# Expert output bias b2: loaded to all partitions, split into fp16 parts and written by ScalarE into the down-projection PSUM banks in place of a bias matmul

A Trainium2 kernel in raw Bass, reviewed for correctness before it was run.

## The reference

~~~python
import numpy as np
import jax
import jax.numpy as jnp
def _softmax(x, axis=-1):
    return jax.nn.softmax(x, axis=axis)
def _gelu(x):
    return jax.nn.gelu(x, approximate=True)
def _silu(x):
    return jax.nn.silu(x)
def _sigmoid(x):
    return jax.nn.sigmoid(x)
def _layernorm(x, axis=-1, eps=1e-05):
    m = jnp.mean(x, axis=axis, keepdims=True)
    v = jnp.var(x, axis=axis, keepdims=True)
    return (x - m) / jnp.sqrt(v + eps)
def _scatter_add(tgt, idx, src, axis=0):
    return tgt.at[idx].add(src)
def _segment_sum(src, seg, n):
    return jax.ops.segment_sum(src, seg, n)
kernel_name = 'mk_seq_preln_d1_jaxref_r8_15c86d'
def setup_inputs(seed: int=0):
    np.random.seed(seed)
    _w = jnp.asarray
    def _L0_attn_setup():
        import jax, jax.numpy as jnp
        import numpy as np
        DIM = 128
        DIM_INNER = 192
        BATCH = 4
        SEQ = 512
        def log_g(x):
            return jnp.where(x >= 0, jnp.log(jax.nn.relu(x) + 0.5), -jax.nn.softplus(-x))
        def associative_scan_log(log_coeffs, log_values):
            a_star = jnp.cumsum(log_coeffs, axis=1)
            log_h0_plus_b = jax.lax.cumlogsumexp(log_values - a_star, axis=1)
            return a_star + log_h0_plus_b
        def _reference_tuple_inner(x, W_hg, b_hg, W_out, b_out, h0):
            seq_len = x.shape[1]
            hg = jnp.einsum('bsd,ed->bse', x, W_hg) + b_hg
            hidden, gate = jnp.split(hg, 2, axis=-1)
            log_coeffs = -jax.nn.softplus(gate)
            log_z = -jax.nn.softplus(-gate)
            log_values = log_z + log_g(hidden)
            prev_log_hidden = jnp.broadcast_to(log_g(h0)[None, None, :], (x.shape[0], 1, h0.shape[0]))
            log_values = jnp.concatenate([prev_log_hidden, log_values], axis=1)
            log_coeffs = jnp.pad(log_coeffs, ((0, 0), (1, 0), (0, 0)))
            log_out = associative_scan_log(log_coeffs, log_values)
            out = jnp.exp(log_out[:, -seq_len:])
            next_hidden = out[:, -1:]
            next_log_hidden = log_out[:, -1:]
            y = jnp.einsum('bsd,ed->bse', out, W_out) + b_out
            return (y, next_hidden, next_log_hidden)
        key = jax.random.key(seed)
        ks = jax.random.split(key, 6)
        s_in = 1.0 / np.sqrt(DIM)
        s_out = 1.0 / np.sqrt(DIM_INNER)
        return {'x': jax.random.normal(ks[0], (BATCH, SEQ, DIM), jnp.float32), 'W_hg': jax.random.normal(ks[1], (2 * DIM_INNER, DIM), jnp.float32) * s_in, 'b_hg': jnp.zeros((2 * DIM_INNER,), jnp.float32), 'W_out': jax.random.normal(ks[2], (DIM, DIM_INNER), jnp.float32) * s_out, 'b_out': jnp.zeros((DIM,), jnp.float32), 'h0': jax.random.normal(ks[3], (DIM_INNER,), jnp.float32)}
    _L0_attn_in = _L0_attn_setup()
    def _L0_ffn_setup():
        import jax, jax.numpy as jnp
        import numpy as np
        B, S, D, H, E, F, K = (2, 128, 128, 16, 8, 512, 2)
        EPS = 1e-05
        def _layernorm(x, g, b):
            mu = jnp.mean(x, axis=-1, keepdims=True)
            var = jnp.mean(jnp.square(x - mu), axis=-1, keepdims=True)
            return (x - mu) * jax.lax.rsqrt(var + EPS) * g + b
        key = jax.random.key(seed)
        ks = jax.random.split(key, 12)
        w = lambda k, shape: jax.random.normal(k, shape, dtype=jnp.float32) * 0.02
        return {'x': jax.random.normal(ks[0], (B, S, D), dtype=jnp.float32), 'ln1_g': jnp.ones((D,), jnp.float32), 'ln1_b': jnp.zeros((D,), jnp.float32), 'ln2_g': jnp.ones((D,), jnp.float32), 'ln2_b': jnp.zeros((D,), jnp.float32), 'Wq': w(ks[1], (D, D)), 'Wk': w(ks[2], (D, D)), 'Wv': w(ks[3], (D, D)), 'Wo': w(ks[4], (D, D)), 'Wg': w(ks[5], (D, E)), 'W1': w(ks[6], (E, D, F)), 'b1': jnp.zeros((E, F), jnp.float32), 'W2': w(ks[7], (E, F, D)), 'b2': jnp.zeros((E, D), jnp.float32)}
    _L0_ffn_in = _L0_ffn_setup()
    _d = {'L0_attn_x': _L0_attn_in['x'], 'L0_attn_W_hg': _L0_attn_in['W_hg'], 'L0_attn_b_hg': _L0_attn_in['b_hg'], 'L0_attn_W_out': _L0_attn_in['W_out'], 'L0_attn_b_out': _L0_attn_in['b_out'], 'L0_attn_h0': _L0_attn_in['h0'], 'L0_ffn_ln1_g': _L0_ffn_in['ln1_g'], 'L0_ffn_ln1_b': _L0_ffn_in['ln1_b'], 'L0_ffn_ln2_g': _L0_ffn_in['ln2_g'], 'L0_ffn_ln2_b': _L0_ffn_in['ln2_b'], 'L0_ffn_Wq': _L0_ffn_in['Wq'], 'L0_ffn_Wk': _L0_ffn_in['Wk'], 'L0_ffn_Wv': _L0_ffn_in['Wv'], 'L0_ffn_Wo': _L0_ffn_in['Wo'], 'L0_ffn_Wg': _L0_ffn_in['Wg'], 'L0_ffn_W1': _L0_ffn_in['W1'], 'L0_ffn_b1': _L0_ffn_in['b1'], 'L0_ffn_W2': _L0_ffn_in['W2'], 'L0_ffn_b2': _L0_ffn_in['b2']}
    _x0 = _d['L0_attn_x']
    _d['L0_attn_x'] = jax.random.normal(jax.random.fold_in(jax.random.key(seed), 1), (32, 256, 128), dtype=_x0.dtype)
    del _x0
    return _d
def reference(L0_attn_x, L0_attn_W_hg, L0_attn_b_hg, L0_attn_W_out, L0_attn_b_out, L0_attn_h0, L0_ffn_ln1_g, L0_ffn_ln1_b, L0_ffn_ln2_g, L0_ffn_ln2_b, L0_ffn_Wq, L0_ffn_Wk, L0_ffn_Wv, L0_ffn_Wo, L0_ffn_Wg, L0_ffn_W1, L0_ffn_b1, L0_ffn_W2, L0_ffn_b2):
    def _L0_attn_ref(x, W_hg, b_hg, W_out, b_out, h0):
        import jax, jax.numpy as jnp
        import numpy as np
        DIM = 128
        DIM_INNER = 192
        BATCH = 4
        SEQ = 512
        def log_g(x):
            return jnp.where(x >= 0, jnp.log(jax.nn.relu(x) + 0.5), -jax.nn.softplus(-x))
        def associative_scan_log(log_coeffs, log_values):
            a_star = jnp.cumsum(log_coeffs, axis=1)
            log_h0_plus_b = jax.lax.cumlogsumexp(log_values - a_star, axis=1)
            return a_star + log_h0_plus_b
        def _reference_tuple_inner(x, W_hg, b_hg, W_out, b_out, h0):
            seq_len = x.shape[1]
            hg = jnp.einsum('bsd,ed->bse', x, W_hg) + b_hg
            hidden, gate = jnp.split(hg, 2, axis=-1)
            log_coeffs = -jax.nn.softplus(gate)
            log_z = -jax.nn.softplus(-gate)
            log_values = log_z + log_g(hidden)
            prev_log_hidden = jnp.broadcast_to(log_g(h0)[None, None, :], (x.shape[0], 1, h0.shape[0]))
            log_values = jnp.concatenate([prev_log_hidden, log_values], axis=1)
            log_coeffs = jnp.pad(log_coeffs, ((0, 0), (1, 0), (0, 0)))
            log_out = associative_scan_log(log_coeffs, log_values)
            out = jnp.exp(log_out[:, -seq_len:])
            next_hidden = out[:, -1:]
            next_log_hidden = log_out[:, -1:]
            y = jnp.einsum('bsd,ed->bse', out, W_out) + b_out
            return (y, next_hidden, next_log_hidden)
        return _reference_tuple_inner(x, W_hg, b_hg, W_out, b_out, h0)[0]
    def _L0_ffn_ref(x, ln1_g, ln1_b, ln2_g, ln2_b, Wq, Wk, Wv, Wo, Wg, W1, b1, W2, b2):
        import jax, jax.numpy as jnp
        import numpy as np
        B, S, D, H, E, F, K = (2, 128, 128, 16, 8, 512, 2)
        EPS = 1e-05
        def _layernorm(x, g, b):
            mu = jnp.mean(x, axis=-1, keepdims=True)
            var = jnp.mean(jnp.square(x - mu), axis=-1, keepdims=True)
            return (x - mu) * jax.lax.rsqrt(var + EPS) * g + b
        Bb, Ss, Dd = x.shape
        Dh = Dd // H
        h = _layernorm(x, ln1_g, ln1_b)
        q = (h @ Wq).reshape(Bb, Ss, H, Dh)
        k = (h @ Wk).reshape(Bb, Ss, H, Dh)
        v = (h @ Wv).reshape(Bb, Ss, H, Dh)
        scores = jnp.einsum('bqhd,bkhd->bhqk', q, k) / jnp.sqrt(jnp.float32(Dh))
        attn = jax.nn.softmax(scores, axis=-1)
        ctx = jnp.einsum('bhqk,bkhd->bqhd', attn, v).reshape(Bb, Ss, Dd)
        x = x + ctx @ Wo
        m = _layernorm(x, ln2_g, ln2_b)
        xt = m.reshape(-1, Dd)
        T = xt.shape[0]
        probs = jax.nn.softmax(xt @ Wg, axis=-1)
        wts, idx = jax.lax.top_k(probs, K)
        wts = wts / jnp.sum(wts, axis=-1, keepdims=True)
        h1 = jax.nn.gelu(jnp.einsum('td,edf->etf', xt, W1) + b1[:, None, :])
        ye = jnp.einsum('etf,efd->etd', h1, W2) + b2[:, None, :]
        sel = ye[idx, jnp.arange(T)[:, None], :]
        moe_out = jnp.sum(wts[..., None] * sel, axis=1).reshape(Bb, Ss, Dd)
        return x + moe_out
    x = L0_attn_x
    x = x + _L0_attn_ref(_layernorm(x, axis=-1), L0_attn_W_hg, L0_attn_b_hg, L0_attn_W_out, L0_attn_b_out, L0_attn_h0)
    x = x + _L0_ffn_ref(_layernorm(x, axis=-1), L0_ffn_ln1_g, L0_ffn_ln1_b, L0_ffn_ln2_g, L0_ffn_ln2_b, L0_ffn_Wq, L0_ffn_Wk, L0_ffn_Wv, L0_ffn_Wo, L0_ffn_Wg, L0_ffn_W1, L0_ffn_b1, L0_ffn_W2, L0_ffn_b2)
    return x
_drawn_inputs = setup_inputs
def setup_inputs(seed=0):
    import zlib
    import numpy as np
    out = dict(_drawn_inputs(seed))
    spreads = {'L0_attn_b_hg': (0.0, 0.1),
     'L0_attn_b_out': (0.0, 0.1),
     'L0_ffn_ln1_g': (1.0, 0.6),
     'L0_ffn_ln1_b': (0.0, 0.8),
     'L0_ffn_ln2_g': (1.0, 0.6),
     'L0_ffn_ln2_b': (0.0, 0.8),
     'L0_ffn_b1': (0.0, 0.8),
     'L0_ffn_b2': (0.0, 0.28)}
    factors = {'L0_attn_h0': 3.165,
     'L0_ffn_Wq': 8.0,
     'L0_ffn_Wk': 8.0,
     'L0_ffn_Wv': 3.4,
     'L0_ffn_Wo': 3.972,
     'L0_ffn_W1': 3.478,
     'L0_ffn_W2': 3.185}
    for name, (base, spread) in spreads.items():
        noise = np.random.default_rng([zlib.crc32(name.encode()), seed]).standard_normal(out[name].shape)
        drawn = base * np.exp(spread * noise) if base else spread * noise
        out[name] = jnp.asarray(drawn.astype(out[name].dtype))
    for name, factor in factors.items():
        out[name] = (out[name] * factor).astype(out[name].dtype)
    return out
~~~

## The kernel before

This version passed the check below.

Parts that the change does not touch are left out, as marked.

~~~python
from contextlib import ExitStack
import numpy as np
import concourse.bass as bass
from concourse import mybir
ALU = mybir.AluOpType
ACT = mybir.ActivationFunctionType
AX = mybir.AxisListType
F32 = mybir.dt.float32
F16 = mybir.dt.float16
I32 = mybir.dt.int32
U32 = mybir.dt.uint32
P = 128
D = 128
NB, SL = 32, 256
T = NB * SL
NT = T // P
NG = NT // 4
NO = NT // 8
DI = 192
HC = DI // 2
HK = 64
NCH = DI // HK
H, DH = 16, 8
NE, F = 8, 512
FC = F // P
BS = 256
# ... lines 27 to 33 left out
NBLK = BLK0[-1]
HN, HBLK = TILE0[1], BLK0[1]
EPS = 1e-5
MUL = 32.0
BIG = 3.0e38
C_ID = 0
C_TRI = C_ID + P
C_KEY = C_TRI + P
C_END = C_KEY + NE
# ... lines 43 to 51 left out
def layer_kernel(nc, x, w_hg, b_hg, w_out, b_out, h0, g1, be1, g2, be2, wq, wk, wv, wo, wg, w1, b1,
                 w2, b2, const, const_sel, const_blk, out):
    x_tok = x.rearrange("b (m p) d -> p (b m) d", p=P)
    out_tok = out.rearrange("b (m p) d -> p (b m) d", p=P)
    xs = nc.dram_tensor("expert_in", (NBLK * BS, 2 * D), F16, kind="Internal").ap()
    ys = nc.dram_tensor("expert_out", (NBLK * BS, D), F32, kind="Internal").ap()
    hl_dram = nc.dram_tensor("qk_parts", (NB, P, 4, SL), F16, kind="Internal").ap()
    ctx = ExitStack()
    with ctx:
        def sb(name, shape, dt=F32):
            return ctx.enter_context(nc.sbuf_tensor(name, shape, dt))
        def sem(name):
            return ctx.enter_context(nc.semaphore(name))
        bank = [ctx.enter_context(nc.psum_tensor(f"bank{k}", [P, 512], F32)) for k in range(8)]
# ... lines 66 to 69 left out
        X = sb("X", [P, NT, D])
        HT = sb("HT", [P, T])
        HTS = HT[:, :].bitcast(F16).rearrange("p (c t) -> p c t", c=2)
        MH = HT[:, :].rearrange("p (n d) -> p n d", d=D)
        V32 = MH
        MHL = HT[:, :].bitcast(F16).rearrange("p (n d) -> p n d", d=2 * D)
        Z = sb("Z", [P, NT, D])
        zflat = Z[:, :, :].rearrange("p n d -> p (n d)")
        mom = sb("mom", [P, 8, 6])
        ssum, sdif, sm2, sq = (sb(n, [P, 8]) for n in ("ssum", "sdif", "sm2", "sq"))
        mean = [sb(f"mean{s}", [P, 8]) for s in range(2)]
        vv, rr, nmr = ([sb(f"{n}{s}", [P, 2, 8]) for s in range(2)] for n in ("vv", "rr", "nmr"))
        mhalf = sb("mhalf", [P, 2, 8])
        xh = [sb(f"xh{s}", [P, 8, D]) for s in range(2)]
        bhg = sb("bhg", [P, 2, NCH])
        bh2 = sb("bh2", [P, 2, NCH])
        h0s = sb("h0s", [P, NCH])
        h0g = sb("h0g", [P, NCH])
        ones16 = sb("ones16", [P, P], F16)
        bqkv = sb("bqkv", [P, 3])
        id16 = sb("id16", [P, P], F16)
        aff = sb("aff", [P, 4])
        wos = sb("wos", [P, D])
        wgs = sb("wgs", [P, NE])
        b1s = sb("b1s", [P, NE * FC])
        b2h = sb("b2h", [P, NE, D], F16)
        wst = [sb(f"wst{s}", [P, F]) for s in range(2)]
        w1h, w1l = (sb(n, [P, NE, F], F16) for n in ("w1h", "w1l"))
        w2p = sb("w2p", [P, NE, FC, 2, D], F16)
        QK = [sb(f"QK{s}", [P, 4, 2, SL], F16) for s in range(4)]
        VA = [sb(f"VA{s}", [P, 16, 64]) for s in range(2)]
        arena = sb("arena", [P, 8640])
        at = [0]
        def view(n, dt=F32):
            words = n if dt == F32 else n // 2
            v = arena[:, at[0]:at[0] + words]
            at[0] += words
            assert at[0] <= 8640
            return v if dt == F32 else v.bitcast(dt)
        at[0] = 6976
        whg = view(2 * 2 * DI, F16).rearrange("p (a c) -> p a c", a=2)
        wout = view(NCH * D).rearrange("p (a d) -> p a d", a=NCH)
        bo16 = view(2 * D, F16).rearrange("p (a d) -> p a d", a=2)
        w3 = view(3 * D).rearrange("p (a d) -> p a d", a=3)
        w3h, w3l = (view(3 * D, F16).rearrange("p (a d) -> p a d", a=3) for _ in range(2))
        at[0] = 0
        def gate_view(k, s):
# ... lines 117 to 120 left out
        bo32 = zflat[:, 6912:6912 + D]
        bo_hi = zflat[:, 7040:7040 + D // 2].bitcast(F16)
        ot = [view(NCH * 512).rearrange("p (c t) -> p c t", c=NCH) for _ in range(2)]
        zero = view(512)
        at[0] = 0
        hl = [view(2 * 4 * SL, F16).rearrange("p (b c t) -> p b c t", b=2, c=4) for _ in range(2)]
        htg = [view(2 * 512, F16).rearrange("p (c t) -> p c t", c=2) for _ in range(2)]
        at[0] = 0
        PT = [view(512) for _ in range(8)]
        CT = view(512).rearrange("p (a t) -> p a t", a=2)
        nmax = [view(2 * H).rearrange("p (t h) -> p t h", t=2) for _ in range(2)]
        nmt = [view(SL, F16)[0:H, :] for _ in range(2)]
        rden = view(2 * H).rearrange("p (t h) -> p t h", t=2)
        CN = view(2 * D).rearrange("p (t d) -> p t d", t=2)
        CNT = view(SL)
        at[0] = 5472
        b2in = view(NE * D).rearrange("p (e d) -> p e d", d=D)
        at[0] = 0
        MT_last = [view(512) for _ in range(2)]
        at[0] = 5472
        MT = view(512)
# ... lines 142 to 148 left out
        blkf = sb("blkf", [1, HBLK])
        blke = sb("blke", [1, NBLK], I32)
        cntn = sb("cntn", [P, NE], I32)
        idx = sb("idx", [P, 2, NT], U32)
        wts = sb("wts", [P, 2, NT])
        at[0] = 0
        XT = [view(2 * BS, F16).rearrange("p (c t) -> p c t", c=2) for _ in range(4)]
        G32 = [view(FC * BS) for _ in range(2)]
        GH, GL = ([QK[s][:, 2 * k:2 * k + 2, :, :].rearrange("p a b t -> p (a b t)") for s in range(4)]
                  for k in range(2))
        YB = [view(2 * D).rearrange("p (h d) -> p h d", h=2) for _ in range(2)]
        at[0] = 0
        gat = [Z, MH]
        ob = [view(4 * D).rearrange("p (n d) -> p n d", n=4) for _ in range(2)]
        cmb = view(4 * D).rearrange("p (n d) -> p n d", n=4)
        const_in = sem("const_in")
        hg_in = sem("hg_in")
        qkv_in = sem("qkv_in")
        bout_in = sem("bout_in")
        params_in = sem("params_in")
        more_in = sem("more_in")
        b2_own = sem("b2_own")
        b2_ready = sem("b2_ready")
        x_in = [sem(f"x_in{k}") for k in range(NO)]
        dve_own = sem("dve_own")
        pool_own = sem("pool_own")
        zero_ready = sem("zero_ready")
        rows_clear = sem("rows_clear")
        ones_ready = sem("ones_ready")
        preset = sem("preset")
        bout_ready = sem("bout_ready")
        whg_ready = sem("whg_ready")
        bias_ready = sem("bias_ready")
        w3_perm = sem("w3_perm")
        w3_ready = sem("w3_ready")
        b3_done = sem("b3_done")
        b3_ready = sem("b3_ready")
        h0_sig = sem("h0_sig")
        norm1 = sem("norm1")
        rs1 = sem("rs1")
        nmr1 = sem("nmr1")
        xh1a = sem("xh1a")
        xh1p = sem("xh1p")
        tp1 = sem("tp1")
# ... lines 193 to 272 left out
        down_done = sem("down_done")
        yb_ready = sem("yb_ready")
        yb_out = [sem(f"yb_out{k}") for k in range(2)]
        gat_in = [sem(f"gat_in{k}") for k in range(1 + GRP0[2] - GRP0[1])]
# ... lines 277 to 281 left out
        NPAR = 24
        ROUTE0 = SEQ0[1] + 4
        LAST = NO - 1
# ... lines 285 to 289 left out
        LEAD = 26
# ... lines 291 to 294 left out
        def octet(buf, j):
            return buf[:, 8 * j:8 * j + 8, :]
        def used(eng, sem_, n):
            if not isinstance(n, int) or n >= 1:
                eng.wait_ge(sem_, n)
        def blocks(eng, first, body, second_part=None):
# ... lines 301 to 309 left out
            for b in range(NBLK - 8, NBLK):
                body(b, b % 4)
        def exists(b):
            return not isinstance(b, int) or 0 <= b < NBLK
        block = ctx.enter_context(nc.Block())
        @block.sync
        def _(sp):
            def load_x(j):
                sp.dma_start(octet(X, j), x_tok[:, 8 * j:8 * j + 8, :]).then_inc(x_in[j], 16)
            def par(dst, src):
                sp.dma_start(dst, src, allow_slow_non_contiguous=True).then_inc(params_in, 16)
            def per_channel(h, col, src):
                for c, lo, hi, u, at_ in ((0, 0, 64, 0, 0), (1, 64, 96, 0, 0), (1, 0, 32, 1, 32), (2, 32, 96, 1, 0)):
                    par(col[64 * h + at_:64 * h + at_ + hi - lo, :, c:c + 1], src[lo:hi, u::2])
            def more(dst, src):
                sp.dma_start(dst, src).then_inc(more_in, 16)
            load_x(0)
            sp.dma_start(cst[:, :], const).then_inc(const_in, 16)
            load_x(1)
            sp.dma_start(whg_in, w_hg).then_inc(hg_in, 16)
            load_x(2)
            load_x(3)
            for k, src in enumerate((wq, wk, wv)):
                sp.dma_start(w3_in[:, k, :], src).then_inc(qkv_in, 16)
            load_x(4)
            load_x(5)
            sp.wait_ge(preset, 2)
            for r in range(4):
                sp.dma_start(bo32[32 * r:32 * r + 1, :], b_out).then_inc(bout_in, 16)
            load_x(6)
            load_x(7)
            for h in range(2):
                par(wout[64 * h:64 * h + 64, :, :], w_out.rearrange("(c r) d -> r c d", r=HK))
                per_channel(h, bhg, b_hg)
                per_channel(h, h0s[:, :].rearrange("p (a c) -> p a c", a=1), h0)
            for k, src in enumerate((g1, be1, g2, be2)):
                par(aff[:, k:k + 1], src)
            par(wos[:, :], wo)
            par(wgs[:, :], wg)
            more(blkn[:, :], const_blk)
            more(b1s[:, :], b1)
            for r in (0, 32):
                more(b2in[r:r + 1, :, :], b2.rearrange("(a e) d -> a e d", a=1))
            sp.wait_ge(x_in[NO - 1], 16)
            sp.wait_ge(zero_ready, 1)
            rows = NBLK * BS // P
            xz = xs.rearrange("(p r) d -> p (r d)", r=rows)
            for k in range(rows * D // 512):
                sp.dma_start(xz[:, 1024 * k:1024 * k + 1024], zero.bitcast(F16)).then_inc(rows_clear, 16)
            sp.wait_ge(qk_zero, 4)
            for s in range(4):
                sp.dma_start(QK[s][31::32, :, :, :].rearrange("j g c t -> j (g c t)"), const_sel).then_inc(edge_in, 16)
            def load_qk(n):
                k = n // 2
                sp.wait_ge(hl_out[k % 2], 16 * (k // 2 + 1))
                if n >= 4:
                    sp.wait_ge(st_done, 16 * (n - 4) + 16)
                else:
                    sp.wait_ge(edge_in, 64)
                for r, (q, k) in enumerate(((0, 2), (1, 2), (0, 3))):
                    sp.dma_start(QK[n % 4][r::4, :, :, :], hl_dram[n, :, q:k + 1:k - q, :]
                                 .rearrange("(m g) c t -> m g c t", g=4)).then_inc(qk_in[n % 4], 16)
            for i in range(NG):
                sp.wait_ge(hi_ready, i + 1)
# ... lines 374 to 382 left out
            def load_weight(k):
# ... lines 384 to 388 left out
                else:
                    sp.dma_start(wst[k % 2][:, :].rearrange("p (c f) -> p c f", c=FC),
                                 w2[e].rearrange("(c f) d -> f c d", f=P)).then_inc(wst_in[k % 2], 16)
            load_max(0)
# ... lines 393 to 400 left out
            def store_block(b, s):
                sp.wait_ge(yb_ready, b + 1)
                sp.dma_start(ys[bass.ds(b * BS, BS), :].rearrange("(h p) d -> p h d", p=P), YB[s])\
                  .then_inc(yb_out[s], 16)
            def load_block(b, q):
                sp.dma_start_transpose(XT[q], xs[bass.ds(b * BS, BS), :]).then_inc(xt_in[q], 16)
            def blocks_io(b, q):
                if exists(b + 7):
                    sp.wait_ge(up_done, b + 4)
                    load_block(b + 7, (q + 3) % 4)
# ... lines 411 to 424 left out
        def _(pool):
            nc.gpsimd.memset(mhalf[:, :, :], -0.5).then_inc(preset, 1)
            def power(j, ready, done, n):
                pool.wait_ge(ready, j + 1)
                nc.gpsimd.tensor_tensor(rr[j % 2][:, 0:n, :], vv[j % 2][:, 0:n, :], mhalf[:, 0:n, :], ALU.pow)\
                    .then_inc(done, 1)
            def scaled(dst, src, j, n, t):
                return nc.gpsimd.tensor_scalar(dst, src, rr[j % 2][:, n, t:t + 1], nmr[j % 2][:, n, t:t + 1],
                                               ALU.mult, ALU.add)
            def power1(j):
# ... lines 435 to 447 left out
            nc.gpsimd.memset(bo16[:, :, :], 0.0).then_inc(preset, 1)
            nc.gpsimd.memset(ones16[:, :], 1.0).then_inc(preset, 1)
            for s in range(2):
                nc.gpsimd.memset(VA[s][:, :, :], 0.0).then_inc(pool_own, 1)
# ... lines 452 to 460 left out
            for j in range(NO):
# ... lines 462 to 467 left out
                if j == 3:
                    pool.wait_ge(whg_ready, 1)
                    nc.gpsimd.tensor_tensor(whg[:, 1, :], whg_in, whg[:, 0, :], ALU.subtract).then_inc(whg_ready, 1)
                if j == 4:
                    pool.wait_ge(bout_in, 64)
                    nc.gpsimd.tensor_copy(bo_hi, bo32).then_inc(pool_own, 1)
                    pool.wait_ge(pool_own, 3)
                    for h in range(2):
# ... lines 476 to 478 left out
                        nc.gpsimd.tensor_tensor(bo16[64 * h + 32:64 * h + 33, 0, :], bo32[64 * h + 32:64 * h + 33, :],
                                                bo_hi[64 * h + 32:64 * h + 33, :], ALU.subtract).then_inc(bout_ready, 1)
                        pool.wait_ge(bout_ready, 2 * h + 2)
                if j == 5:
# ... lines 483 to 496 left out
            pool.wait_ge(w3_ready, 1)
            nc.gpsimd.tensor_tensor(w3l[:, :, :], w3[:, :, :], w3h[:, :, :], ALU.subtract).then_inc(w3_ready, 1)
            def power3(j):
                if j >= 2:
# ... lines 501 to 528 left out
            def expand(b):
# ... lines 530 to 532 left out
                src = V32[:, 2 * b:2 * b + 2, :].rearrange("p k (h e d) -> p (k h) e d", e=2, d=DH)
                dst = VA[b % 2][:, :, :].rearrange("p a c -> p (a c)")
                for gg in range(2):
                    last = nc.gpsimd.tensor_copy(
                        VA[b % 2][:, :, 48 * gg:48 * gg + DH], src[:, :, gg, :])
                    last.then_inc(va_ready, 1)
            def split_weight(k):
                e, src = k % NE, wst[k % 2][:, :]
                if k < NE:
                    whi, wlo = w1h[:, e, :], w1l[:, e, :]
                else:
                    src = src.rearrange("p (c d) -> p c d", d=D)
                    whi, wlo = w2p[:, e, :, 0, :], w2p[:, e, :, 1, :]
                pool.wait_ge(wst_in[k % 2], 16 * (k // 2 + 1))
                if k < NE:
                    pool.wait_ge(b1_done, k + 1)
                    nc.gpsimd.tensor_scalar(src, src, aff[:, 2:3], 1.0, ALU.mult, ALU.mult).then_inc(w1_own, 1)
                    pool.wait_ge(w1_own, k + 1)
                nc.gpsimd.tensor_copy(whi, src).then_inc(wsplit, 1)
                pool.wait_ge(wsplit, 2 * k + 1)
                nc.gpsimd.tensor_tensor(wlo, src, whi, ALU.subtract).then_inc(wsplit, 1)
            pool.wait_ge(rows_clear, 16 * (NBLK * BS // 512))
            expand(0)
            expand(1)
            nc.gpsimd.memset(b2h[:, :, :], 0.0).then_inc(b2_own, 1)
            pool.wait_ge(more_in, 64)
            pool.wait_ge(b2_own, 1)
            for r in (0, 32):
                nc.gpsimd.tensor_copy(b2h[r:r + 1, :, :], b2in[r:r + 1, :, :]).then_inc(b2_own, 1)
            pool.wait_ge(b2_own, 3)
            nc.gpsimd.tensor_tensor(b2h[32:33, :, :], b2in[32:33, :, :], b2h[32:33, :, :], ALU.subtract)\
                .then_inc(b2_ready, 1)
            pool.wait_ge(b2_ready, 1)
            def small5(op, *args):
                op(*args).then_inc(ln5_own, 1)
            def moments5(j):
                T_, S_ = nc.gpsimd.tensor_tensor, nc.gpsimd.tensor_scalar
                pool.wait_ge(st5, j + 1)
                if j:
                    pool.wait_ge(xh5, 2 * j)
                small5(T_, ssum[:, :], mom[:, :, 1], mom[:, :, 4], ALU.add)
                small5(T_, sdif[:, :], mom[:, :, 1], mom[:, :, 4], ALU.subtract)
                small5(T_, sm2[:, :], mom[:, :, 2], mom[:, :, 5], ALU.add)
                pool.wait_ge(ln5_own, 7 * j + 3)
                small5(S_, mean[0][:, :], ssum[:, :], 0.5, 0.0, ALU.mult, ALU.add)
                small5(T_, sq[:, :], sdif[:, :], sdif[:, :], ALU.mult)
                pool.wait_ge(ln5_own, 7 * j + 5)
                small5(S_, sq[:, :], sq[:, :], D / 4.0, 0.0, ALU.mult, ALU.add)
                pool.wait_ge(ln5_own, 7 * j + 6)
                small5(T_, sq[:, :], sm2[:, :], sq[:, :], ALU.add)
                pool.wait_ge(ln5_own, 7 * j + 7)
                S_(vv[0][:, 0, :], sq[:, :], 1.0 / D, EPS, ALU.mult, ALU.add).then_inc(norm5, 1)
                pool.wait_ge(norm5, j + 1)
                T_(rr[0][:, 0, :], vv[0][:, 0, :], mhalf[:, 0, :], ALU.pow).then_inc(rs5, 1)
            def normed5(j, g):
# ... lines 588 to 591 left out
                for t in range(4 * g, 4 * g + 4):
                    last = nc.gpsimd.tensor_scalar(xh[j % 2][:, t, :], Z[:, 8 * j + t, :], mean[0][:, t:t + 1],
                                                   rr[0][:, 0, t:t + 1], ALU.subtract, ALU.mult)
                last.then_inc(xh5, 1)
            def hi5(j):
# ... lines 597 to 599 left out
            def lo5(j):
                pool.wait_ge(hi5_ready, j + 1)
                nc.gpsimd.tensor_tensor(octet(MHL, j)[:, :, D:2 * D], xh[j % 2][:, :, :], octet(MHL, j)[:, :, 0:D],
                                        ALU.subtract).then_inc(mh_ready, 1)
            def base(j):
                nc.gpsimd.tensor_tensor(octet(X, j), octet(X, j), octet(Z, j), ALU.add).then_inc(base_ready, 1)
            def scatter(n, k):
                pool.indirect_dma_start(xs, bass.IndirectOffsetOnAxis(idx[:, k, n:n + 1], 0),
                                        MHL[:, n, :], None).then_inc(scattered[n // HN], 16)
            def scatter_step(i):
                return 16 * (ROUTE0 + 4) + i * 12 // 5
            sent = [0]
            def scatter_due(before):
                i = sent[0]
                if i < 2 * HN and scatter_step(i) < before:
# ... lines 615 to 620 left out
                    return True
                return False
            for b in range(2, NB + 1):
                if b < NB:
# ... lines 625 to 665 left out
            for part in range(2):
                for s in range(2):
                    pool.wait_ge(yb_out[s], 8 * BLK0[part + 1])
                for n in range(TILE0[part], TILE0[part + 1]):
                    done = gat_in[1 + (n - HN) // 4 if part else 0]
                    for k in range(2):
                        if part == 0:
                            pool.wait_ge(down_done, HBLK + (2 * n + k) * (HBLK - 2) // (2 * HN) + 1)
                        pool.indirect_dma_start(gat[k][:, n, :], None, ys[0:BS * BLK0[part + 1], :],
                                                bass.IndirectOffsetOnAxis(idx[:, k, n:n + 1], 0))\
                            .then_inc(done, 16)
        @block.scalar
        def _(act):
            def copy(dst, src):
                return nc.scalar.activation(dst, src, ACT.Copy)
            def normed1(j):
                act.wait_ge(nmr1, j + 1)
# ... lines 683 to 704 left out
            act.wait_ge(b3_done, 1)
            copy(bqkv[:, :], bank[3][:, 0:3]).then_inc(b3_ready, 1)
            act.wait_ge(bias_ready, 1)
            nc.scalar.activation(h0g[:, :], h0s[:, :], ACT.Sigmoid).then_inc(h0_sig, 1)
            def gates(u):
                s, c, k = u % 3, u % NCH, u % 2
                H_, G_ = bank[2 * k][:, :], bank[2 * k + 1][:, :]
# ... lines 712 to 728 left out
            def hi3(i):
                act.wait_ge(tp3, i + 1)
                if i >= 2:
                    act.wait_ge(qkv_done, i - 1)
                copy(htg[i % 2][:, 0, :], bank[6 + i % 2][:, :]).then_inc(ht_hi, 1)
            def parts3(i):
                s = i % 2
# ... lines 736 to 742 left out
                last.then_inc(hi_ready, 1)
                copy(V32[:, 4 * i:4 * i + 4, :], bank[3 * s + 2][:, :].rearrange("p (n d) -> p n d", d=D))\
                    .then_inc(v3_ready, 1)
            act.wait_ge(scan_done, 2 * NCH * NO)
# ... lines 747 to 764 left out
            def ctx_evac(b):
                act.wait_ge(pv_done, 4 * b + 4)
                if b:
                    act.wait_ge(ctt_done, b)
                copy(CT, bank[5][:, :].rearrange("p (a t) -> p a t", a=2)).then_inc(ct_ready, 1)
            def cnt_evac(b):
                act.wait_ge(cnt_done, b + 1)
# ... lines 772 to 803 left out
                last = nc.scalar.activation(xh[LAST % 2][:, t, :], Z[:, 8 * LAST + t, :], ACT.Identity,
                                            bias=nmr[1][:, 0, t:t + 1], scale=rr[1][:, 0, t:t + 1])
            last.then_inc(xh5a, 1)
            for g in range(2):
                act.wait_ge(tp5, 2 * LAST + g + 1)
                nc.scalar.activation(MT_last[g], bank[g][:, :], ACT.Identity, bias=aff[:, 3:4], scale=aff[:, 2:3])\
                    .then_inc(mt_ready, 1)
            act.wait_ge(xh5a, 1)
            act.wait_ge(xh5d, 1)
            copy(octet(MHL, LAST)[:, :, 0:D], xh[LAST % 2][:, :, :]).then_inc(hi5_ready, 1)
            exp_gate(1)
            act.wait_ge(tab_ready, 1)
            def gelu(b, s):
                e = act.value_load(blke[0:1, bass.ds(b, 1)], min_val=0, max_val=NE - 1)
                act.wait_ge(up_done, b + 1)
                used(act, gl_ready, b - 1)
                for c in range(FC):
                    last = nc.scalar.activation(G32[s][:, BS * c:BS * c + BS],
                                                bank[2 + 2 * s + c // 2][:, BS * (c % 2):BS * (c % 2) + BS],
                                                ACT.Gelu_apprx_tanh, bias=b1s[:, bass.ds(e * FC + c, 1)])
                last.then_inc(gelu_done, 1)
            def experts(b, q):
                if exists(b + 2):
                    gelu(b + 2, q % 2)
            blocks(act, -2, experts, second_part=lambda: act.wait_ge(tab_ready, 2))
        @block.vector
        def _(dve):
            V = nc.vector
            count = [0]
            def own(ins):
                ins.then_inc(dve_own, 1)
                count[0] += 1
            def settled():
                dve.wait_ge(dve_own, count[0])
            def stats(j, buf):
                for t in range(8):
                    last = V.bn_stats(mom[:, t, :], buf[:, 8 * j + t, :])
                own(last)
                settled()
            def moments(j, done, second=False):
                s = j % 2
                V.tensor_tensor(ssum[:, :], mom[:, :, 1], mom[:, :, 4], ALU.add)
                V.tensor_tensor(sdif[:, :], mom[:, :, 1], mom[:, :, 4], ALU.subtract)
                own(V.tensor_tensor(sm2[:, :], mom[:, :, 2], mom[:, :, 5], ALU.add))
                settled()
                V.tensor_scalar(mean[s][:, :], ssum[:, :], 0.5, None, ALU.mult)
# ... lines 850 to 940 left out
            def parts3(i):
                s = i % 2
                dve.wait_ge(hi_ready, i + 1)
                for c in range(2):
                    last = V.scalar_tensor_tensor(hl[s][:, :, 2 * c + 1, :],
                                                  bank[3 * s + c][:, :].rearrange("p (b t) -> p b t", b=2),
                                                  bqkv[:, c:c + 1], hl[s][:, :, 2 * c, :], ALU.add, ALU.subtract)
                last.then_inc(lo_ready, 1)
            for j in range(NO):
# ... lines 950 to 972 left out
            def b1_add(k):
                dve.wait_ge(b1_done, k + 1)
                dve.wait_ge(more_in, 64)
                V.tensor_tensor(b1s[:, FC * k:FC * k + FC], b1s[:, FC * k:FC * k + FC],
                                bank[7][:, 256 + FC * k:256 + FC * k + FC], ALU.add).then_inc(b1_added, 1)
            def ctx_norm(b):
                dve.wait_ge(ctt_done, b + 1)
# ... lines 980 to 984 left out
                V.tensor_tensor(CN.rearrange("p t (h d) -> p t h d", d=DH), src[:, :, :, 0:DH],
                                rden[:, :, :, None].broadcast_to([P, 2, H, DH]), ALU.mult).then_inc(cn_ready, 1)
            def ctx_add(b):
                dve.wait_ge(wo_done, b + 1)
# ... lines 989 to 1011 left out
            def route(part):
# ... lines 1013 to 1023 left out
                dve.wait_ge(ones_ready, 1)
                dve.wait_ge(more_in, 64)
                for src, oh, m, r in ((lg, oh1, m1, r1), (l2, oh2, m2, r2)):
                    step(V.tensor_reduce(m, by_tile(src), AX.X, ALU.max))
# ... lines 1028 to 1036 left out
                    if src is lg:
                        step(V.scalar_tensor_tensor(l2, oh1, -BIG, lg, ALU.mult, ALU.add))
                        yield
                V.tensor_tensor(dif, m2, m1, ALU.subtract).then_inc(dif_ready, 1)
                yield
                step(V.tensor_tensor(by_expert(ohs).rearrange("p e n -> p n e"), by_tile(oh1), by_tile(oh2), ALU.add))
# ... lines 1043 to 1083 left out
                yield
                V.tensor_scalar(blke[:, of_blocks], blkf[:, 0:nb], float(NE - 1), None, ALU.min).then_inc(tab_ready, 1)
                yield
                dve.wait_ge(exp6, part + 1)
# ... lines 1088 to 1137 left out
            def split(b, q):
                dve.wait_ge(gelu_done, b + 1)
                used(dve, down_done, b - 3)
                V.tensor_copy(GH[q], G32[q % 2]).then_inc(gh_own, 1)
                dve.wait_ge(gh_own, b + 1)
                V.tensor_tensor(GL[q], G32[q % 2], GH[q], ALU.subtract).then_inc(gl_ready, 1)
            def y_out(b, s):
                dve.wait_ge(down_done, b + 1)
                used(dve, yb_out[s], 8 * (b - s))
                V.tensor_reduce(YB[s], bank[6 + s][:, :].rearrange("p (h k d) -> p h d k", h=2, k=2), AX.X, ALU.add)                    .then_inc(yb_ready, 1)
            def experts(b, q):
                if exists(b - 1):
# ... lines 1150 to 1175 left out
        def _(pe):
            def mm(dst, lhsT, rhs, start=True, stop=True):
                return nc.tensor.matmul(dst, lhsT, rhs, start=start, stop=stop)
            def transposes(bk, src, t0):
# ... lines 1180 to 1325 left out
            def b1_shift(k, half):
                if half == 0:
                    pe.wait_ge(wst_in[k % 2], 16 * (k // 2 + 1))
                    pe.wait_ge(x3_ready, k + 1)
                for c in range(FC // 2 * half, FC // 2 * half + FC // 2):
                    last = mm(bank[7][:, 256 + FC * k + c:256 + FC * k + c + 1], wst[k % 2][:, P * c:P * c + P],
                              aff[:, 3:4])
                if half == 1:
# ... lines 1334 to 1343 left out
            def ctx_n(b):
# ... lines 1345 to 1347 left out
                last.then_inc(cnt_done, 1)
            def ctx_o(b, more):
                pe.wait_ge(cnt_ready, b + 1)
                if more:
                    pe.wait_ge(nmt_ready, b + 3)
                for qt in range(2):
                    last = mm(bank[7][:, P * qt:P * qt + P], CNT[:, P * qt:P * qt + P], wos[:, :])
                last.then_inc(wo_done, 1)
            def tp5_group(k):
                j, g = divmod(k, 2)
                pe.wait_ge(xh5, k + 1)
                transposes(bank[6], xh[j % 2], 4 * g).then_inc(tp5, 1)
            def logits(k, dst, mt, tiles=range(4)):
                if tiles[0] == 0:
                    pe.wait_ge(mt_ready, k + 1)
                for t in tiles:
                    last = mm(dst[:, NE * t:NE * t + NE], mt[:, P * t:P * t + P], wgs[:, :])
                if tiles[-1] == 3:
                    last.then_inc(lg_done, 1)
            def counts(part, dst):
                pe.wait_ge(tot_ready, part + 1)
                mm(dst[:, 0:NE], ones[:, 0:P], tot)
                mm(dst[:, NE:2 * NE], cst[:, C_TRI:C_TRI + P], tot).then_inc(cnt_sum, 1)
            pe.wait_ge(lo_ready, NG - 1)
            pe.wait_ge(v3_ready, NG - 1)
            for u in range(LEAD):
                scores(0, u, False, True)
                if u == 17:
                    max_t(0)
# ... lines 1377 to 1421 left out
            pe.wait_ge(wsplit, 4 * NE)
            pe.wait_ge(b2_ready, 1)
            def expert_of(b):
                return pe.value_load(blke[0:1, bass.ds(b, 1)], min_val=0, max_val=NE - 1)
            def up_part(w, e, c):
                return w[:, bass.ds(e, 1), P * c:P * c + P].rearrange("p a f -> p (a f)")
            def up(b, q, e):
                for c in range(FC):
                    dst = bank[2 + 2 * (q % 2) + c // 2][:, BS * (c % 2):BS * (c % 2) + BS]
                    mm(dst, up_part(w1h, e, c), XT[q][:, 0, :], stop=False)
                    yield
                    mm(dst, up_part(w1h, e, c), XT[q][:, 1, :], start=False, stop=False)
                    yield
                    last = mm(dst, up_part(w1l, e, c), XT[q][:, 0, :], start=False)
                    if c < FC - 1:
                        yield
                last.then_inc(up_done, 1)
                yield
            def down(b, q, e):
                for h in range(2):
                    dst = bank[6 + q % 2][:, 2 * P * h:2 * P * h + 2 * P]
                    for c in range(FC):
                        x = slice(BS * c + P * h, BS * c + P * h + P)
                        w = w2p[:, bass.ds(e, 1), c, :, :].rearrange("p a k d -> p (a k d)")
                        mm(dst, GH[q][:, x], w, start=c == 0, stop=False)
                        yield
                        w = w2p[:, bass.ds(e, 1), c, 0, :].rearrange("p a d -> p (a d)")
                        mm(dst[:, 0:P], GL[q][:, x], w, start=False, stop=False)
                        yield
                    last = mm(dst[:, P:2 * P], ones16[:, :], b2h[:, bass.ds(e, 1), :].rearrange("p a d -> p (a d)"),
                              start=False)
                    if h == 0:
                        yield
                last.then_inc(down_done, 1)
                yield
            known = {}
            carried = [pe.alloc_register(f"expert{k}") for k in range(4)]
            def experts(b, q):
                looped = not isinstance(b, int)
                u, qu = b + 3, (q + 3) % 4
                base = q if looped else b
                if looped and q == 0:
                    known.clear()
                    known.update((k, pe.snap(carried[k], min_val=0, max_val=NE - 1)) for k in range(4))
                if not looped and b == NBLK - 8:
                    known.clear()
                for x, k in ((u, base + 3), (b, base)):
                    if exists(x) and k not in known:
                        known[k] = expert_of(x)
                ups, downs = [], []
                if exists(u):
                    pe.wait_ge(xt_in[qu], 4 * (u - qu) + 16)
                    used(pe, gelu_done, u - 1)
                    ups = up(u, qu, known[base + 3])
                if exists(b):
                    pe.wait_ge(gl_ready, b + 1)
                    used(pe, yb_ready, b - 1)
                    downs = down(b, q, known[base])
                for turn in range(12):
                    for _ in zip(range(1), ups):
                        pass
                    for _ in zip(range(1 + turn % 2), downs):
                        pass
                    if turn == 4 and exists(b + 4):
                        known[base + 4] = expert_of(b + 4)
                    if turn == 8 and (looped and q == 3 or not looped and b == 3):
                        for k in range(4):
                            pe.reg_mov(carried[k], known[4 + k])
            blocks(pe, -3, experts, second_part=lambda: pe.wait_ge(tab_ready, 2))
def kernel(**inputs):
    import concourse.bacc as bacc
    from concourse.bass_utils import run_bass_kernel_spmd
    a = {k: np.asarray(v) for k, v in inputs.items()}
    const, const_sel, const_blk = constants()
    arrays = {
        "x": a["L0_attn_x"],
        "w_hg": a["L0_attn_W_hg"].T,
        "b_hg": a["L0_attn_b_hg"].reshape(4, HC).T,
# ... lines 1500 to 1511 left out
        "w1": a["L0_ffn_W1"],
        "b1": a["L0_ffn_b1"].reshape(NE, FC, P).transpose(2, 0, 1).reshape(P, NE * FC),
        "w2": a["L0_ffn_W2"],
        "b2": a["L0_ffn_b2"],
        "const": const,
        "const_sel": const_sel,
        "const_blk": const_blk,
    }
    arrays = {k: np.ascontiguousarray(v) for k, v in arrays.items()}
    nc = bacc.Bacc("TRN2", target_bir_lowering=False, num_devices=1)
    args = [nc.dram_tensor(k, v.shape, mybir.dt.from_np(v.dtype), kind="ExternalInput").ap()
            for k, v in arrays.items()]
    args.append(nc.dram_tensor("out", (NB, SL, D), F32, kind="ExternalOutput").ap())
# ... lines 1525 to 1527 left out
~~~

## The change

The change takes the b2 bias matmul off TensorE in the expert down projection. b2 is broadcast by one DMA to all 128 partitions and GpSimd splits it into fp16 high and low parts in `b2b`. For each block ScalarE copies the chosen expert's two parts into both halves of bank 6 or 7, and the down matmuls then accumulate onto them with `start=False`. A new semaphore `bias_set` hands the prepared bank from ScalarE to TensorE, and ScalarE takes over the wait for the bank's previous evacuation.

~~~diff
--- before.py
+++ after.py
@@ -91,9 +91,9 @@
         aff = sb("aff", [P, 4])
         wos = sb("wos", [P, D])
         wgs = sb("wgs", [P, NE])
         b1s = sb("b1s", [P, NE * FC])
-        b2h = sb("b2h", [P, NE, D], F16)
+        b2b = sb("b2b", [P, NE, 2, D], F16)
         wst = [sb(f"wst{s}", [P, F]) for s in range(2)]
         w1h, w1l = (sb(n, [P, NE, F], F16) for n in ("w1h", "w1l"))
         w2p = sb("w2p", [P, NE, FC, 2, D], F16)
         QK = [sb(f"QK{s}", [P, 4, 2, SL], F16) for s in range(4)]
@@ -167,8 +167,9 @@
         bout_in = sem("bout_in")
         params_in = sem("params_in")
         more_in = sem("more_in")
         b2_own = sem("b2_own")
+        bias_set = sem("bias_set")
         b2_ready = sem("b2_ready")
         x_in = [sem(f"x_in{k}") for k in range(NO)]
         dve_own = sem("dve_own")
         pool_own = sem("pool_own")
@@ -347,10 +348,9 @@
             par(wos[:, :], wo)
             par(wgs[:, :], wg)
             more(blkn[:, :], const_blk)
             more(b1s[:, :], b1)
-            for r in (0, 32):
-                more(b2in[r:r + 1, :, :], b2.rearrange("(a e) d -> a e d", a=1))
+            more(b2in, b2.rearrange("(a e) d -> a e d", a=1).broadcast_to([P, NE, D]))
             sp.wait_ge(x_in[NO - 1], 16)
             sp.wait_ge(zero_ready, 1)
             rows = NBLK * BS // P
             xz = xs.rearrange("(p r) d -> p (r d)", r=rows)
@@ -553,16 +553,12 @@
                 nc.gpsimd.tensor_tensor(wlo, src, whi, ALU.subtract).then_inc(wsplit, 1)
             pool.wait_ge(rows_clear, 16 * (NBLK * BS // 512))
             expand(0)
             expand(1)
-            nc.gpsimd.memset(b2h[:, :, :], 0.0).then_inc(b2_own, 1)
-            pool.wait_ge(more_in, 64)
+            pool.wait_ge(more_in, 48)
+            nc.gpsimd.tensor_copy(b2b[:, :, 0, :], b2in).then_inc(b2_own, 1)
             pool.wait_ge(b2_own, 1)
-            for r in (0, 32):
-                nc.gpsimd.tensor_copy(b2h[r:r + 1, :, :], b2in[r:r + 1, :, :]).then_inc(b2_own, 1)
-            pool.wait_ge(b2_own, 3)
-            nc.gpsimd.tensor_tensor(b2h[32:33, :, :], b2in[32:33, :, :], b2h[32:33, :, :], ALU.subtract)\
-                .then_inc(b2_ready, 1)
+            nc.gpsimd.tensor_tensor(b2b[:, :, 1, :], b2in, b2b[:, :, 0, :], ALU.subtract).then_inc(b2_ready, 1)
             pool.wait_ge(b2_ready, 1)
             def small5(op, *args):
                 op(*args).then_inc(ln5_own, 1)
             def moments5(j):
@@ -821,11 +817,19 @@
                     last = nc.scalar.activation(G32[s][:, BS * c:BS * c + BS],
                                                 bank[2 + 2 * s + c // 2][:, BS * (c % 2):BS * (c % 2) + BS],
                                                 ACT.Gelu_apprx_tanh, bias=b1s[:, bass.ds(e * FC + c, 1)])
                 last.then_inc(gelu_done, 1)
+            def out_bias(b, s):
+                e = act.value_load(blke[0:1, bass.ds(b, 1)], min_val=0, max_val=NE - 1)
+                used(act, yb_ready, b - 1)
+                copy(bank[6 + s][:, :].rearrange("p (h x) -> p h x", h=2),
+                     b2b[:, bass.ds(e, 1), :, :].rearrange("p a k d -> p a (k d)").broadcast_to([P, 2, 2 * D]))\
+                    .then_inc(bias_set, 1)
             def experts(b, q):
                 if exists(b + 2):
                     gelu(b + 2, q % 2)
+                if exists(b + 1):
+                    out_bias(b + 1, (q + 1) % 2)
             blocks(act, -2, experts, second_part=lambda: act.wait_ge(tab_ready, 2))
         @block.vector
         def _(dve):
             V = nc.vector
@@ -1442,17 +1446,14 @@
                     dst = bank[6 + q % 2][:, 2 * P * h:2 * P * h + 2 * P]
                     for c in range(FC):
                         x = slice(BS * c + P * h, BS * c + P * h + P)
                         w = w2p[:, bass.ds(e, 1), c, :, :].rearrange("p a k d -> p (a k d)")
-                        mm(dst, GH[q][:, x], w, start=c == 0, stop=False)
+                        mm(dst, GH[q][:, x], w, start=False, stop=False)
                         yield
                         w = w2p[:, bass.ds(e, 1), c, 0, :].rearrange("p a d -> p (a d)")
-                        mm(dst[:, 0:P], GL[q][:, x], w, start=False, stop=False)
-                        yield
-                    last = mm(dst[:, P:2 * P], ones16[:, :], b2h[:, bass.ds(e, 1), :].rearrange("p a d -> p (a d)"),
-                              start=False)
-                    if h == 0:
-                        yield
+                        last = mm(dst[:, 0:P], GL[q][:, x], w, start=False, stop=c == FC - 1)
+                        if h == 0 or c < FC - 1:
+                            yield
                 last.then_inc(down_done, 1)
                 yield
             known = {}
             carried = [pe.alloc_register(f"expert{k}") for k in range(4)]
@@ -1474,9 +1475,9 @@
                     used(pe, gelu_done, u - 1)
                     ups = up(u, qu, known[base + 3])
                 if exists(b):
                     pe.wait_ge(gl_ready, b + 1)
-                    used(pe, yb_ready, b - 1)
+                    pe.wait_ge(bias_set, b + 1)
                     downs = down(b, q, known[base])
                 for turn in range(12):
                     for _ in zip(range(1), ups):
                         pass
~~~

## The check

The check is the build for the chip, then a run in the instruction-level simulator with its race detector on. The run must end, and the outputs must be finite and agree with the reference within bounds. The ways it can end:

A. it passes
B. a data race: two accesses to the same memory (SBUF, PSUM or DRAM) that nothing orders, a PSUM bank conflict among them
C. a semaphore race: a wait that different increments can meet, or an increment or clear that is not ordered with a wait and can change what the wait sees
D. deadlock or hang: instructions wait on each other for ever, whether the build finds the cycle, the simulator stops, or the run times out
E. NaN or inf turns up in an output or on the way
F. wrong values: finite, but they differ from the reference by more than the check allows
G. a read of memory that was never written or still holds another tile's data, or an access out of bounds
H. the build refuses the kernel: no space, an operand or instruction that the hardware rules do not allow, or a check of the builder such as low-precision accumulation
I. the chip stops the program with an error

## The review, before the run

**Count on `more_in` (least trust).**
- Before the change, SP made four `more(...)` calls: `blkn`, `b1s` and two rows of `b2in`. Each adds 16, so the total was 64.
- The two row loads are now one call, `more(b2in, b2.rearrange(...).broadcast_to([P, NE, D]))`. The total is 3 × 16 = 48.
- GpSimd's wait was lowered to match: `pool.wait_ge(more_in, 48)`.
- Two VectorE waits appear in no hunk of the diff. `b1_add` has `dve.wait_ge(more_in, 64)`, and `route` has the same line.
- No other visible line increments `more_in`. An extra increment in an omitted part is unlikely, because 64 was exactly the sum of the four loads that the old waits had to cover.

The first `b1_add(0)`, or `route` if it came sooner, therefore waits for 64 on a semaphore that stops at 48. VectorE runs in order, so `ctx_norm`, `ctx_add`, the statistics and routing behind it never run. TensorE, ScalarE and GpSimd then block on VectorE's semaphores. `b1_add` belongs to weight preparation during attention, so this happens well before the first expert block.

**PSUM seed (second fault, behind the first).**
- All down matmuls now use `start=False` over data written by ScalarE. The Trainium skill, "PSUM — Partial Sum Buffer", says ScalarE writes do not set the written bits. A matmul without the first flag overwrites where the bit is clear.
- In bank 7, `ctx_o` issues two default `start=True` matmuls. The second clears the bank's bits and sets only columns 128–255.
- If `ctx_o` is the bank's last user, block 1 loses its high bias part for h=0 and both parts for h=1. Bank 6, last seen used by `transposes`, is doubtful for block 0 in the same way.
- Later blocks find all bits set. On a chip this would be a wrong-value fault, but the run does not reach it.

**Bank handover, safe.**
- `out_bias(b)` waits `used(act, yb_ready, b - 1)`, so block b−2 in the same bank has been reduced.
- TensorE waits `pe.wait_ge(bias_set, b + 1)`, which carries that order on. Dropping its own `yb_ready` wait is sound.
- For blocks 0 and 1, ScalarE has passed `xh5d` and `up_done`. These follow VectorE's last `ctx_add` and the earlier TensorE work.

**Order of the expert loop, safe.**
- `out_bias(b)` sits in ScalarE's trip b−1, after `gelu(b+1)`. It needs `y_out(b-2)`, hence `down(b-2)`, which TensorE issues in trip b−2. There is no cycle.
- `bias_set` rises once per block for 0..NBLK−1, and the parity `(q + 1) % 2` matches `bank[6 + q % 2]`.

**GpSimd split, safe.** `b2_own` 1 orders the high copy before the subtract. `b2_ready` 1 gates TensorE through `pe.wait_ge(b2_ready, 1)`. ScalarE reads `b2b` only after TensorE's first up matmuls, so it is ordered too.

**Arena, safe.** `b2in` covers words 5472–6495. The visible attention views end at 5472, and `MT` reuses the space only after GpSimd has passed `b2_ready`.

**Build, doubtful.**
- `b2b` costs 2 KiB more per partition. The visible tensors sum to roughly 207 KiB against about 208 KiB usable, which is close.
- The view `"p a k d -> p a (k d)"` is `[P, 1, 256]` and is broadcast to `[P, 2, 256]`. Like every other visible `broadcast_to`, it keeps the rank.

**Numerics, safe.** High plus low fp16 parts lose nothing that matters, and `y_out` still adds the two column groups.

Chances: A 2%, B 2%, C 2%, D 79%, E 1%, F 4%, G 1%, H 8%, I 1%.

Forecast: D

## The result

The version deadlocked.

~~~text
DeadlockException: Deadlock detected!
simulate(): machine quiescent with 9 timeline(s) still parked — deadlock:
  core 0 I-1001: parked on DeviceAcquire { device: Engine { engine: Pool, component: WAIT_STAGE }, role: OTHER, parts: DeviceParts { mask: 65535, mode: 0 } }
  core 0 I-1003: parked on DeviceAcquire { device: Engine { engine: Pool, component: WAIT_STAGE }, role: OTHER, parts: DeviceParts { mask: 65535, mode: 0 } }
  core 0 I-1005: parked on DeviceAcquire { device: Engine { engine: Pool, component: WAIT_STAGE }, role: OTHER, parts: DeviceParts { mask: 65535, mode: 0 } }
  core 0 I-10088: parked on SemWait { wait: SyncWait { sync_type: semaphore, id: 223, ant_name: Some("b1_added"), wait_mode: sem_ge_imm, wait_value: Some(1), wait_reg: None }, receive_overhead_ns: 12 }
  core 0 I-231: parked on SemWait { wait: SyncWait { sync_type: semaphore, id: 172, ant_name: Some("nmt_ready"), wait_mode: sem_ge_imm, wait_value: Some(4), wait_reg: None }, receive_overhead_ns: 0 }
  core 0 I-2948: parked on SemWait { wait: SyncWait { sync_type: semaphore, id: 177, ant_name: Some("st_done"), wait_mode: sem_ge_imm, wait_value: Some(42), wait_reg: None }, receive_overhead_ns: 4 }
  core 0 I-6705: parked on SemWait { wait: SyncWait { sync_type: semaphore, id: 105, ant_name: Some("more_in"), wait_mode: sem_ge_imm, wait_value: Some(64), wait_reg: None }, receive_overhead_ns: 7 }
  core 0 I-6707: parked on DeviceAcquire { device: Engine { engine: DVE, component: WAIT_STAGE }, role: OTHER, parts: DeviceParts { mask: 65535, mode: 0 } }
  core 0 I-999: parked on SemWait { wait: SyncWait { sync_type: semaphore, id: 222, ant_name: Some("b1_done"), wait_mode: sem_ge_imm, wait_value: Some(2), wait_reg: None }, receive_overhead_ns: 35 }
  The program has branches, so an instruction said to be still to come may never run.
  Core 0: DVE is stuck at I-6705 (TensorTensor, kernel.py:980): more_in (Sem105) is 48 and must be >= 64. Everything found on this core that adds to it has run; SP I-96 (DMACopy, kernel.py:326) is the last in program order.
  Core 0: PE is stuck at I-10088 (EventSemaphore, just before kernel.py:1182): b1_added (Sem223) is 0 and must be >= 1. DVE I-6705 (TensorTensor, kernel.py:980) would add 1, but DVE is stuck at it; 7 more instructions would add to it.
  Core 0: PL is stuck at I-999 (TensorScalarPtr, kernel.py:549): b1_done (Sem222) is 1 and must be >= 2. PE I-10177 (Matmult, kernel.py:1182) would add 1, but comes 74 instructions after I-10088, where PE is stuck; 6 more instructions would add to it.
[cut]
~~~

## Why

**The cause.** `more_in` counts the loads that SP issues through `more`, whose body is `sp.dma_start(dst, src).then_inc(more_in, 16)`.
- Before the change there were four calls: `blkn`, `b1s` and two rows of `b2in` from `for r in (0, 32):`. They gave 4 × 16 = 64.
- The change replaces the two row loads with one broadcast load, `more(b2in, b2.rearrange("(a e) d -> a e d", a=1).broadcast_to([P, NE, D]))`. The total is now 3 × 16 = 48.

Three visible lines waited for the old total. GpSimd's was lowered to `pool.wait_ge(more_in, 48)`. The two on VectorE, in `b1_add` and in `route`, still read `dve.wait_ge(more_in, 64)`.

**How the message follows.**
- On SP, the last `more` call comes before `sp.wait_ge(x_in[NO - 1], 16)`. The tool says everything found that adds to `more_in` has run, with SP I-96 last in program order. The count is 48 and stays there.
- On VectorE, the `b1_add` tensor_tensor falls on line 980 of the new file. I-6705 is that add, waiting for `more_in` ≥ 64. `b1_added` is still 0 and seven more instructions would add to it after this one, out of `NE` = 8. It is therefore the first call, `b1_add(0)`. Its other wait, `b1_done` ≥ 1, is met, since `b1_done` is 1.
- On TensorE, I-10088 waits for `b1_added` ≥ 1, which that VectorE add would give. I-10177, which would raise `b1_done` to 2, comes 74 instructions later.
- On GpSimd, I-999 at line 549 is the tensor_scalar in `split_weight`. It waits for `b1_done` ≥ 2, which `pool.wait_ge(b1_done, k + 1)` asks for at k = 1. That increment lies behind TensorE's wait.

The three engines that the message names do not wait in a circle. GpSimd waits for TensorE, TensorE waits for VectorE, and VectorE waits for increments that no instruction makes. The timelines parked on a `WAIT_STAGE` are further instructions of GpSimd and VectorE. The message, which is cut, does not name the engines behind the waits on `nmt_ready` and `st_done`.

**Repair.** None is shown. The smallest one that the evidence supports is to write `dve.wait_ge(more_in, 48)` in both `b1_add` and `route` (not run). Changing only the first would move the hang to `route`, where the same 64 stands. It would remove this hang at its cause and does not weaken the ordering, because 48 is the full total of the three loads. A wait for the full total cannot be met while one of them is outstanding. The `bias_set` handshake, the shape of `b2b` and the `start=False` matmuls have nothing to do with this hang.

**Not settled.** The simulator started, so the build accepted the space and the `broadcast_to`. Whether the repaired kernel gives right values is open. The expert matmuls now accumulate on data that ScalarE writes. The Trainium skill's "PSUM — Partial Sum Buffer" says such writes leave the written-bits alone, and that a matmul without the first flag overwrites where a bit is clear. Which columns of banks 6 and 7 have clear bits at the first expert blocks depends partly on lines left out. No run reached that code.

## On a chip

Yes, the kernel would hang on a chip too: the code issues three loads worth 48 in all, and no instruction brings `more_in` to 64. The Trainium skill's "Debugging Trainium Hangs" names unsatisfiable semaphore waits as a cause of kernel hangs, which end in an execution timeout; no chip run is shown.

## The review in hindsight

The forecast and the cause were both right. The deciding step was to recount the producers ("The total is 3 × 16 = 48") and then look for every wait on the same semaphore, including lines that "appear in no hunk of the diff". It also placed the stop at the first `b1_add(0)`, or at `route` if that came sooner, and noted that `route` holds the same stale number.

One detail was loose: "TensorE, ScalarE and GpSimd then block on VectorE's semaphores". The run shows GpSimd parked on `b1_done`, which TensorE raises. It is held by VectorE only through TensorE's wait on `b1_added`. The visible `pool.wait_ge(b1_done, k + 1)` in `split_weight`, with TensorE's `b1_shift` before it, pointed that way.

The doubt about space is closed by the run, since the simulator started. The PSUM seed concern remains untested.

## What to carry to other kernels

When a change merges, drops or adds a DMA that increments a shared semaphore, recompute the final total and search the whole file for every wait on that semaphore, on every engine. A diff shows the waits that were edited and a little context; a stale one may lie outside it, as both did here. A wait above the final total hangs with no cycle, and the longer list of parked engines may be only its consequence, so begin with the semaphore for which everything that adds to it has already run.
